# Loser-list compaction rewritten to shift packed words in place, with a new word layout and new prefix scans

A Trainium2 kernel in raw Bass, reviewed for correctness before it was run.

## The reference

~~~python
import numpy as np
import jax
import jax.numpy as jnp
def _softmax(x, axis=-1):
    return jax.nn.softmax(x, axis=axis)
def _gelu(x):
    return jax.nn.gelu(x, approximate=True)
def _silu(x):
    return jax.nn.silu(x)
def _sigmoid(x):
    return jax.nn.sigmoid(x)
def _layernorm(x, axis=-1, eps=1e-05):
    m = jnp.mean(x, axis=axis, keepdims=True)
    v = jnp.var(x, axis=axis, keepdims=True)
    return (x - m) / jnp.sqrt(v + eps)
def _scatter_add(tgt, idx, src, axis=0):
    return tgt.at[idx].add(src)
def _segment_sum(src, seg, n):
    return jax.ops.segment_sum(src, seg, n)
kernel_name = 'mk_gnn_preln_d1_gnn_r8_0cdbfd'
def setup_inputs(seed: int=0):
    np.random.seed(seed)
    _w = jnp.asarray
    def _rec_inputs():
        import jax
        import jax.numpy as jnp
        _gk = jax.random.key(seed)
        x = -0.0008691 + 1 * jax.random.normal(jax.random.fold_in(_gk, 1), (6250, 128), jnp.float32)
        _s = jax.random.randint(jax.random.fold_in(_gk, 2), (100000,), 0, 6250, jnp.int32)
        _d = jax.random.randint(jax.random.fold_in(_gk, 3), (100000,), 0, 6250, jnp.int32)
        _loop = jnp.arange(6250, dtype=jnp.int32)
        src = jnp.concatenate([_s, _d, _loop])
        dst = jnp.concatenate([_d, _s, _loop])
        _o = jnp.argsort(dst, stable=True)
        src = src[_o]
        dst = dst[_o]
        return (x, src, dst)
    x, src, dst = _rec_inputs()
    def _L0_gnn_setup():
        import jax, jax.numpy as jnp
        import numpy as np
        N_NODES = 1250
        N_EDGES = 80000
        IN_CH = 128
        OUT_CH = 128
        key = jax.random.key(seed)
        k1, k2, k3, k4 = jax.random.split(key, 4)
        x = jax.random.normal(k1, (N_NODES, IN_CH), dtype=jnp.float32)
        edge_index = jax.random.randint(k2, (2, N_EDGES), 0, N_NODES, dtype=jnp.int64)
        bound = 1.0 / np.sqrt(2 * IN_CH)
        W = jax.random.uniform(k3, (OUT_CH, 2 * IN_CH), dtype=jnp.float32, minval=-bound, maxval=bound)
        b = jax.random.uniform(k4, (OUT_CH,), dtype=jnp.float32, minval=-bound, maxval=bound)
        return {'x': x, 'W': W, 'b': b, 'edge_index': edge_index}
    _L0_gnn_all = _L0_gnn_setup()
    _L0_gnn_in = {k: v for k, v in _L0_gnn_all.items() if k in ('W', 'b')}
    del _L0_gnn_all
    return {'x': x, 'src': src, 'dst': dst, 'L0_gnn_W': _L0_gnn_in['W'], 'L0_gnn_b': _L0_gnn_in['b']}
def reference(x, src, dst, L0_gnn_W, L0_gnn_b):
    import jax
    import jax.numpy as jnp
    def _L0_gnn_ref(x, W, b, edge_index):
        import jax, jax.numpy as jnp
        import numpy as np
        N_NODES = 1250
        N_EDGES = 80000
        IN_CH = 128
        OUT_CH = 128
        src, dst = (edge_index[0], edge_index[1])
        x_i = x[dst]
        x_j = x[src]
        feat = jnp.concatenate([x_i, x_j - x_i], axis=-1)
        msg = feat @ W.T + b
        out = jax.ops.segment_max(msg, dst, num_segments=x.shape[0])
        return jnp.where(jnp.isfinite(out), out, 0.0)
    edge_index = jnp.stack([src, dst])
    h = jnp.maximum(_layernorm(x, axis=-1), 0.0)
    x = x + _L0_gnn_ref(h, L0_gnn_W, L0_gnn_b, edge_index)
    return x
_drawn_inputs = setup_inputs
def setup_inputs(seed=0):
    import zlib
    import numpy as np
    out = dict(_drawn_inputs(seed))
    spreads = {}
    factors = {}
    for name, (base, spread) in spreads.items():
        noise = np.random.default_rng([zlib.crc32(name.encode()), seed]).standard_normal(out[name].shape)
        drawn = base * np.exp(spread * noise) if base else spread * noise
        out[name] = jnp.asarray(drawn.astype(out[name].dtype))
    for name, factor in factors.items():
        out[name] = (out[name] * factor).astype(out[name].dtype)
    return out
~~~

## The kernel before

This version passed the check below.

Parts that the change does not touch are left out, as marked.

~~~python
import math
from contextlib import ExitStack
import concourse.bass as bass
from concourse import mybir
P = 128
F32 = mybir.dt.float32
BF16 = mybir.dt.bfloat16
I32 = mybir.dt.int32
I16 = mybir.dt.int16
U8 = mybir.dt.uint8
F8 = mybir.dt.float8e3
U32 = mybir.dt.uint32
ALU = mybir.AluOpType
ACT = mybir.ActivationFunctionType
AX = mybir.AxisListType
EPS = 1e-5
LOW = -(2.0 ** 126)
GROUP = 4
STEPS = 8
GATHERS = 4
SLOTS = 6
FLYING = 2
KS = 64
KM = 48
SPAN = 1792
PARTS = ((0, 15, 136), (15, 49, 368))
FIRST_CAP = 192
LEFT = FIRST_CAP - PARTS[0][2]
OHS, AHEAD = 8, 6
CHUNK = 481
CUTS = ((36, 400), (44, 472), (47, 496), (49, 504))
FINALS_FROM, FINALS_EVERY = 432, 8
LANDING, MARGIN, MOST_STEPS = 4.6, 1.5, 4
JOINS = 2
UNITS = ((0, 4), (4, 7), (7, 10), (10, 13))
PAD = 8190
MOST_AT_ONCE = 616
IS_LOSER = 8192
IS_SELF = -16384
NO_NODE = -9000.0
SPIKE = 1 << 17
J_AT = 14
SHIFT_AT = 20
def stages(h):
    a, z, _ = PARTS[h]
    return ((z - a) * KS + LEFT * h - 1).bit_length()
def signed(v):
    return v - (1 << 32) if v >= 1 << 31 else v
FLAG_PIECES, WORD_PIECES = 6, 5
EARLY_TREES = 6
TREES_FROM = 2
def window(g):
    per_tile, before, upto = 32.0 / 49, g // 2 * 4, min(g // 2 * 4 + 3, 48)
    low, high = per_tile * before, per_tile * upto
    first = max(0, math.floor(low - 2.75 * math.sqrt(low)))
    count = max(8, -(-(math.ceil(high + 2.75 * math.sqrt(high) + 2) - first) // 4) * 4)
    first = min(first, KM - count)
    return first, first + count
def last_halvings(g):
    first, end = window(g)
    n, left = (end - first) // 4, []
    while n > 2:
        n -= n // 2
        left.append(n)
    return left
def tree_pieces(g):
    first, end = window(g)
    half = (end - first) // 2 * 100
    costs = [0.17 + half * 0.00052, 0.17 + half * 0.00026]
    if g % 2 or g == 24:
        costs += [0.17 + n * 200 * 0.00052 for n in last_halvings(g)] + [0.4]
    return [("tree", c) for c in costs]
def schedule():
    pieces = [("lists", 11.0, 2.2), ("check", 1.1, 1.5), ("check", 1.9, 1.5), ("check", 1.9, 1.5)]
    pieces += [("sort", 1.42, 1.5)] * 21 + [("tiles", 2.3, 1.7)]
    pieces += [("flags", cost, 1.8) for cost in (2.05, 2.6, 2.5, 2.5, 1.4)]
    pieces += [("words", cost, 1.8) for cost in (6.0, 3.0, 1.2, 3.0)]
    trees = 0
    for i in range(stages(1)):
        long = i < stages(1) - 3
        pieces += [("move", 2.85 if long else 1.4, 1.5), ("move", 2.75 if long else 0.9, 1.5)]
        if TREES_FROM <= i < TREES_FROM + EARLY_TREES:
            pieces += [(name, cost, 1.6) for name, cost in tree_pieces(trees)]
            trees += 1
    pieces += [("list", 2.2, 1.4), ("verdict", 0.2, 1.3)]
    pieces += [("disorder", 0.8, 1.3)]
    for t in range(49):
        for r in range(4):
            pieces += [("round", (2.15, 1.65, 1.65, 1.65)[r], 1.26)]
        if trees < 25:
            pieces += [(name, cost, 1.3) for name, cost in tree_pieces(trees)]
            trees += 1
    first, total = PARTS[0][2], PARTS[0][2] + PARTS[1][2]
    finals = {FINALS_FROM + g * FINALS_EVERY: GROUP for g in range(CUTS[0][0] // GROUP)}
    now, issue, n, landed, done, listed, steps = 0.0, 0.0, 0, [], [], None, []
    for name, cost, gather in pieces:
        now += cost
        if name == "list":
# ... lines 99 to 122 left out
def edgeconv(nc, x, src, dst, W, b, out):
# ... lines 124 to 132 left out
    WIN = SPAN + hop + 1
    chk_p = 125
    chk_w = edges // chk_p
    CT = sum(c for _, _, c in PARTS)
# ... lines 137 to 147 left out
    near_table = nc.dram_tensor("near_table", (tiles * P, D), F32, kind="Internal").ap()
    running_max = nc.dram_tensor("running_max", (CT * P, D), F32, kind="Internal").ap()
    src_pad = nc.dram_tensor("src_pad", (edges + KS,), I32, kind="Internal").ap()
    winners = nc.dram_tensor("winners", (tiles, tiles * P), U8, kind="Internal").ap()
    turned = nc.dram_tensor("turned", (tiles * P,), F32, kind="Internal").ap()
# ... lines 153 to 158 left out
    with ExitStack() as ctx:
        def sb(name, shape, dt):
            return ctx.enter_context(nc.sbuf_tensor(name, shape, dt))
        def sem(name):
            return ctx.enter_context(nc.semaphore(name))
        near = sb("near", [P, tiles, 3, D], BF16)
        acc = sb("acc", [P, tiles * P], F32)
        base = sb("base", [P, tiles, D], F32)
        ohs = sb("ohs", [P, 9816], F32)
        hT = sb("hT", [P, tiles * P], F32)
        rows = sb("rows", [P, SLOTS * GATHERS, D], F32)
        maxima = sb("maxima", [P, 2, STEPS, D], F32)
        sorts_mem = sb("sorts_mem", [P, 2, KS, wide], I16)
        S0, S1 = sorts_mem[:, 0, :, :], sorts_mem[:, 1, :, :]
        k2 = sb("k2", [P, KM, wide], I16)
        M = sb("M", [P, tiles, wide], U8)
        idx = sb("idx", [P, CT], I32)
        fresh = sb("fresh", [P, CT], F32)
        iot16 = sb("iot16", [P, KS * 15], I16)
        nid = sb("nid", [P, tiles], I16)
        under = sb("under", [P, KM], I16)
        over = sb("over", [P, KM], I16)
        last_j = sb("last_j", [P, 1], F32)
        left_count = sb("left_count", [P, 1], F32)
        left_sb = sb("left", [P, LEFT], I32)
        left_real_sb = sb("left_real", [P, LEFT], F32)
        twice_mean = sb("twice_mean", [P, tiles], F32)
        var = sb("var", [P, tiles], F32)
        j_bias = sb("j_bias", [P, tiles], F32)
        lowest = sb("lowest", [P, 1], F32)
        one_step = sb("one_step", [P, 1], F32)
        std = sb("std", [P, tiles], F32)
        rstd = sb("rstd", [P, tiles], F32)
        shift = sb("shift", [P, tiles], F32)
        eps = sb("eps", [P, 1], F32)
        wT = sb("wT", [P, 2, D], F32)
# ... lines 195 to 197 left out
        unit = sb("unit", [P, P], BF16)
        zero_i = sb("zero_i", [1, KS], I32)
        part_i = sb("part_i", [P, 1], I32)
        tgt_i = sb("tgt_i", [P, 56], I32)
        off_i = sb("off_i", [P, tiles], I32)
        iota_f = sb("iota_f", [P, P], F32)
        part_f = sb("part_f", [P, 1], F32)
        tgt = sb("tgt", [P, 56], F32)
# ... lines 206 to 209 left out
        row_low = sb("row_low", [P, 1], F32)
        smp_i = sb("smp_i", [P, 4], I32)
        smp = sb("smp", [P, 4], F32)
        begin_f = sb("begin_f", [P, 1], F32)
# ... lines 214 to 234 left out
        hop_i = early_f[:, 1024:1152].bitcast(I32)
        iota_i = early_f[:, 1152:1280].bitcast(I32)
        x_nat = acc[:, :].rearrange("p (j d) -> p j d", d=D)
        y = [hT[:, i * 2400:(i + 1) * 2400].bitcast(BF16).rearrange("p (a k j) -> p a k j", a=2, k=KM) for i in range(2)]
# ... lines 239 to 241 left out
        oh_bytes += [ohs[:, i * tiles * P // 4:(i + 1) * tiles * P // 4].bitcast(U8) for i in range(OHS - 2)]
        oh = [one[:, :].bitcast(F8) for one in oh_bytes]
        win_i = ohs[:, 0:WIN].bitcast(I32)
        win = ohs[:, 0:WIN]
        L = ohs[:, 3072:3072 + tiles * KS].bitcast(I32).rearrange("p (j k) -> p j k", k=KS)
        chk_i = ohs[:, 6208:6208 + chk_w + 1].bitcast(I32)
        chk = ohs[:, 7868:7868 + chk_w + 1]
        stats = ohs[:, 9520:9520 + tiles * 6].rearrange("p (j c) -> p j c", c=6)
        prefix = [ohs[:, 0:960]]
        picks = [ohs[:, 1920:2880], ohs[:, 2416:4832]]
        e1 = [ohs[:, 960:1440].bitcast(I16), ohs[:, 4832:6048].bitcast(I16)]
        e2 = [ohs[:, 1440:1920].bitcast(I16), ohs[:, 6048:7264].bitcast(I16)]
        z_of_second = PARTS[1][1] - PARTS[1][0]
        loser_bits = e1[1][:, 0:KS * (z_of_second + 1)].rearrange("p (k j) -> p k j", k=KS)[:, :, 0:z_of_second]
        rows_f = rows[:, :, :].rearrange("p t d -> p (t d)")
        second_shift = ohs[:, 0:2416].bitcast(I32)
        words = [[rows_f[:, i * 1024:(i + 1) * 1024].bitcast(I32) for i in range(3)],
                 [ohs[:, 4832:7248].bitcast(I32), ohs[:, 7264:9680].bitcast(I32), ohs[:, 2416:4832].bitcast(I32)]]
        iot_s = rows_f[:, 0:KS * 15].bitcast(I32)
        rowsF = hT[:, :].rearrange("p (j d) -> p j d", d=D)
        ps = ctx.enter_context(nc.psum_tensor("ps", [P, 8 * 512], F32))
        def bank(i):
            return ps[:, i * 512:(i + 1) * 512]
        def run_at(n):
            return maxima[:, n // STEPS % 2, n % STEPS, :]
        wT_ps = bank(7)[:, 0:2 * D]
        count_ps = bank(7)[:, 256:257]
# ... lines 269 to 279 left out
        zero_set = sem("zero_set")
        iota_set = sem("iota_set")
        limits_set = sem("limits_set")
        dve_step = sem("dve_step")
# ... lines 284 to 361 left out
        def _(sp):
# ... lines 363 to 377 left out
            sp.wait_ge(base_pad_set, 1)
            sp.dma_start(base[0:most, :, :], x_rows[0:most, :, :]).then_inc(xs_in, 16)
            sp.dma_start(base[most:lastp, :, :], x_rows[most:lastp, :, :]).then_inc(xs_in, 16)
            sp.dma_start(base[lastp:P, 0:lastj, :], x[lastp * tiles:nodes, :][None, :, :]).then_inc(xs_in, 16)
            for g, (a, z) in enumerate(spans):
                sp.wait_ge(near_ready, g + 1)
# ... lines 384 to 394 left out
            def load(t):
# ... lines 396 to 402 left out
                stored[0] = max(stored[0], b + 1)
                sp.dma_start(oh_bytes[t % OHS], winners[t:t + 1, :].to_broadcast([P, tiles * P])).then_inc(bytes_in[t % OHS], 16)
            def maxima_store(i):
                sp.wait_ge(chain, (i + 1) * STEPS - (i == all_blocks - 1))
# ... lines 407 to 452 left out
        def _(act):
# ... lines 454 to 466 left out
            def normalise(g):
                act.wait_ge(rstd_ready, 1 if spans[g][1] <= halves[0][1] else 2)
                if g >= 2:
                    act.wait_ge(xT_made, g - 1)
# ... lines 471 to 506 left out
            for g, (a, z) in enumerate(spans):
                act.wait_ge(self_made, g + 1)
                nc.scalar.copy(base[:, a:z, :], bank(g % 3)[:, 0:(z - a) * D].rearrange("p (j d) -> p j d", d=D)).then_inc(base_ready, 1)
            for g, (a, z) in enumerate(spans):
                act.wait_ge(own_made, g + 1)
# ... lines 512 to 529 left out
            for j in range(a, z):
                last = nc.scalar.activation(numbers[:, LEFT + (j - a) * KS:LEFT + (j - a + 1) * KS], S1[:, :, j], ACT.Identity,
                                            bias=j_bias[:, j:j + 1])
            last.then_inc(numbers_ready, 1)
            act.wait_ge(losers_known, 1)
            nc.scalar.activation(picks[1][:, LEFT:at].rearrange("p (j k) -> p j k", k=KS),
                                 loser_bits.rearrange("p k j -> p j k"), ACT.Identity, bias=one_step[:, 0:1],
                                 scale=-float(1 << SHIFT_AT)).then_inc(stays_ready, 1)
            for g in range(EARLY_TREES):
                distances(g)
# ... lines 540 to 543 left out
        def edge_by_edge(pool):
            HALF = P // 2
            LOAD = 1024
# ... lines 547 to 595 left out
            pool.wait_ge(turned_out, 80)
            by_node = some[:, :, None].to_broadcast([P, tiles, D])
            nc.gpsimd.tensor_tensor(base[:, :, :], base[:, :, :], x_again[:, :, :], ALU.subtract)
            pool.drain()
            nc.gpsimd.tensor_tensor(base[:, :, :], base[:, :, :], by_node, ALU.mult)
            pool.drain()
            nc.gpsimd.tensor_tensor(base[:, :, :], base[:, :, :], x_again[:, :, :], ALU.add)
            pool.drain()
        @block.gpsimd
        def _(pool):
            nc.gpsimd.iota(hop_i[:, :], [[tiles, P]], base=0, channel_multiplier=0).then_inc(iota_set, 1)
            nc.gpsimd.iota(part_i[:, :], [[0, 1]], base=0, channel_multiplier=1).then_inc(iota_set, 1)
            nc.gpsimd.iota(iota_i[:, :], [[1, P]], base=0, channel_multiplier=0).then_inc(iota_set, 1)
            nc.gpsimd.iota(tgt_i[:, :], [[1, 56]], base=0, channel_multiplier=tiles).then_inc(iota_set, 1)
            nc.gpsimd.iota(off_i[:, :], [[-256, tiles]], base=0, channel_multiplier=0).then_inc(iota_set, 1)
            nc.gpsimd.memset(x_nat[:, full, :], 0.0).then_inc(x_pad_set, 1)
            nc.gpsimd.iota(iot_s, [[1, KS * 15]], base=1, channel_multiplier=0).then_inc(iota_set, 1)
            for q in range(1, len(closes)):
                if closes[q] > closes[q - 1]:
                    nc.gpsimd.memset(under[:, closes[q - 1]:closes[q]], 4 * sum(c <= closes[q - 1] for c in closes) - 1)
            for q in range(1, len(opens)):
                if opens[q] > opens[q - 1]:
                    nc.gpsimd.memset(over[:, opens[q - 1]:opens[q]], 4 * sum(c <= opens[q - 1] for c in opens) - 1)
# ... lines 619 to 629 left out
            def finals(a, z):
                cap = next(cap for cut, cap in CUTS if z <= cut)
                for j in range(a, z):
                    nc.gpsimd.indirect_dma_start(
                        rowsF[:, j, :], None, running_max[0:cap * P, :],
                        bass.IndirectOffsetOnAxis(end_row[:, j:j + 1], 0)).then_inc(final_in[j // GROUP], 16)
            def stored(blocks):
# ... lines 637 to 777 left out
        def _(dve):
# ... lines 779 to 783 left out
                dve.wait_ge(dve_step, own[0])
            V = nc.vector
            V.memset(base[96:P, lastj:tiles, :], 0.0).then_inc(base_pad_set, 1)
            V.memset(chk_i[:, chk_w:chk_w + 1], 1 << 14).then_inc(chk_pad_set, 1)
            then(V.memset(ones[:, :], 1.0))
            then(V.memset(eps[:, :], EPS))
            then(V.memset(lowest[:, :], -2.0 ** 32))
            then(V.memset(one_step[:, :], float(1 << SHIFT_AT)))
            then(V.memset(flags[:, :], 0.0))
            then(V.memset(deg[:, tiles:wide], 0.0))
            then(V.memset(S0[:, :, tiles:wide], PAD))
            V.memset(zero_i[:, :], 0).then_inc(zero_set, 1)
            dve.wait_ge(iota_set, 5)
            then(V.tensor_copy(hop_f[:, :], hop_i[:, :]))
            then(V.tensor_copy(part_f[:, :], part_i[:, :]))
            then(V.tensor_copy(iota_f[:, :], iota_i[:, :]))
            then(V.tensor_copy(off[:, :], off_i[:, :]))
            then(V.tensor_copy(tgt[:, :], tgt_i[:, :]))
            settled()
            V.tensor_scalar(ident[:, :], iota_f[:, :], part_f[:, 0:1], None, ALU.is_equal).then_inc(ident_set, 1)
            V.tensor_scalar(unit[:, :], iota_f[:, :], part_f[:, 0:1], -1.0, ALU.is_equal, ALU.mult).then_inc(ident_set, 1)
            dve.wait_ge(smp_in, 16)
            then(V.tensor_copy(smp[:, :], smp_i[:, :]))
# ... lines 807 to 809 left out
            then(V.tensor_scalar(past[:, :], tgt[:, :], float(nodes), float(edges), ALU.is_ge, ALU.mult))
            then(V.tensor_scalar(spike[:, :], part_f[:, :], -float(SPIKE), 1.0, ALU.mult, ALU.add))
            then(V.tensor_scalar(is_row[:, :], part_f[:, :], float(P - 1), None, ALU.is_lt))
            then(V.tensor_scalar(row_low[:, :], part_f[:, :], float(P - 1), LOW, ALU.is_equal, ALU.mult))
            settled()
            then(V.tensor_scalar(tgt[:, :], tgt[:, :], float(nodes - 1), None, ALU.min))
# ... lines 816 to 823 left out
            def statistics(h):
# ... lines 825 to 835 left out
                settled()
                V.scalar_tensor_tensor(var[:, at], var[:, at], 1.0 / D, std[:, at], ALU.mult, ALU.add).then_inc(var_ready, 1)
            def scales(h):
                at = slice(*halves[h])
                dve.wait_ge(std_ready, h + 1)
                then(V.reciprocal(rstd[:, at], std[:, at]))
                settled()
                V.scalar_tensor_tensor(shift[:, at], twice_mean[:, at], -0.5, rstd[:, at],
                                       ALU.mult, ALU.mult).then_inc(rstd_ready, 1)
            def find(a, z):
                for c in range(a, z, 8):
                    then(V.max_index(pos[:, c:c + 8], tgt[:, c:c + 8], win))
            def begins(h):
# ... lines 849 to 851 left out
                settled()
                then(V.scalar_tensor_tensor(start[:, at], start[:, at], begin_f[:, 0:1], past[:, at], ALU.add, ALU.max))
                settled()
                then(V.tensor_scalar(start[:, at], start[:, at], float(edges), 0.0, ALU.min, ALU.max))
                settled()
                a, z, _ = PARTS[h]
                V.tensor_copy(start_i[:, a:z], start[:, a:z]).then_inc(starts_ready, 1)
                then(V.tensor_tensor(deg[:, a:z], start[:, a + 1:z + 1], start[:, a:z], ALU.subtract))
            statistics(0)
            scales(0)
            then(V.tensor_scalar(has[:, 0:tiles], tgt_i[:, 0:tiles], float(nodes), None, ALU.is_ge))
            settled()
            then(V.scalar_tensor_tensor(nid[:, :], has[:, 0:tiles], NO_NODE, tgt_i[:, 0:tiles], ALU.mult, ALU.add))
            dve.wait_ge(iota_set, 6)
            then(V.tensor_copy(iot16[:, :], iot_s))
            dve.wait_ge(win_in, 16)
            then(V.tensor_copy(win, win_i))
            settled()
            find(0, 16)
            begins(0)
            statistics(1)
# ... lines 873 to 878 left out
            then(V.tensor_tensor(flags[:, 0:1], win[:, WIN - 1:WIN], tgt[:, tiles:wide], ALU.is_lt))
            settled()
            then(V.tensor_reduce(spare[:, 0:1], deg[:, :], AX.X, ALU.max))
            settled()
            then(V.tensor_scalar(flags[:, 1:2], spare[:, 0:1], float(KS), None, ALU.is_gt))
            then(V.memset(run_at(0), LOW))
            then(V.tensor_scalar(j_bias[:, :], iota_f[:, 0:tiles], float(1 << J_AT), float(IS_LOSER), ALU.mult, ALU.add))
            settled()
            def check():
                dve.wait_ge(chk_in, 32)
                then(V.tensor_copy(chk[0:chk_p, :], chk_i[0:chk_p, :]))
                yield
                settled()
                gap = chk_i[0:chk_p, 0:chk_w].bitcast(F32)
                then(V.scalar_tensor_tensor(gap, chk[0:chk_p, 1:chk_w + 1], 0.0, chk[0:chk_p, 0:chk_w],
                                            ALU.add, ALU.is_lt, accum_out=flags[0:chk_p, 2:3]))
                yield
                settled()
                then(V.scalar_tensor_tensor(gap, chk[0:chk_p, 1:chk_w + 1], 0.0, chk[0:chk_p, 0:chk_w],
                                            ALU.add, ALU.not_equal, accum_out=flags[0:chk_p, 3:4]))
                yield
            def columns(h):
                a, z, _ = PARTS[h]
                return a, z, (wide if z == tiles else z)
            def lists(h):
                a, z, q = columns(h)
                dve.wait_ge(list_in[h], 16 * (z - a))
                then(V.tensor_tensor(S1[:, :, a:q], iota_f[:, 0:KS, None].to_broadcast([P, KS, q - a]),
                                     deg[:, None, a:q].to_broadcast([P, KS, q - a]), ALU.is_ge))
                settled()
                then(V.scalar_tensor_tensor(S0[:, :, a:z], S1[:, :, a:z], float(PAD),
# ... lines 910 to 943 left out
            def tile_numbers():
# ... lines 945 to 947 left out
                settled()
                V.tensor_tensor(k2[:, :, :], S1[:, 0:KM, :], tiles_of, ALU.add).then_inc(k2_ready, 1)
                dve.wait_ge(k2_ready, 1)
            def loser_flags(h):
                a, z, q = columns(h)
                n = q - a
                S = S1[:, :, a:q]
                J = S0[:, :, a:q]
# ... lines 956 to 980 left out
                settled()
                then(V.tensor_tensor(eq[:, 0:o, :], eq[:, 0:o, :], far, ALU.max))
                then(V.tensor_scalar(J, S, P - 1, None, ALU.bitwise_and))
                yield
                settled()
                then(V.scalar_tensor_tensor(eq, J, float(P - 1), eq, ALU.is_equal, ALU.max))
                yield
                settled()
                real = z - a
                if h:
                    V.tensor_tensor(loser_bits, loser_bits, ne[:, :, 0:real], ALU.mult).then_inc(losers_known, 1)
                    yield
                    return
                lin = picks[h][:, LEFT * h:LEFT * h + real * KS].rearrange("p (j k) -> p k j", k=KS)
                for u, v in in_parts(0, KS, MOST_AT_ONCE // real):
                    then(V.tensor_tensor(lin[:, u:v, :], eq[:, u:v, 0:real], ne[:, u:v, 0:real], ALU.mult))
                yield
                settled()
                yield
            def first_words():
                a, z, _ = PARTS[0]
                n, at = z - a, (z - a) * KS
                pick, r = picks[0][:, 0:at], prefix[0][:, 0:at]
                settled()
                then(V.tensor_tensor_scan(r, pick, pick, 0.0, ALU.add, ALU.max))
                by_j = words[0][0][:, 0:at].rearrange("p (j k) -> p j k", k=KS)
                pick_by_j = pick.rearrange("p (j k) -> p j k", k=KS)
                sorted_by_j = S1[:, :, a:z].rearrange("p k j -> p j k")
                number_by_j = iota_f[:, a:z, None].to_broadcast([P, n, KS])
                for u, v in in_parts(0, n, MOST_AT_ONCE // KS):
                    then(V.scalar_tensor_tensor(by_j[:, u:v, :], pick_by_j[:, u:v, :], float(IS_LOSER), sorted_by_j[:, u:v, :],
                                                ALU.mult, ALU.add))
                settled()
                for u, v in in_parts(0, at):
                    then(V.scalar_tensor_tensor(words[0][1][:, u:v], r[:, u:v], -1.0, iot16[:, u:v], ALU.mult, ALU.add))
                for u, v in in_parts(0, n, MOST_AT_ONCE // KS):
                    then(V.scalar_tensor_tensor(by_j[:, u:v, :], number_by_j[:, u:v, :], float(1 << J_AT), by_j[:, u:v, :],
                                                ALU.mult, ALU.add))
                then(V.tensor_copy(tot[:, 1:n + 1], r[:, KS - 1:at:KS]))
                then(V.memset(tot[:, 0:1], 0.0))
                settled()
                for u, v in in_parts(0, at, 2 * MOST_AT_ONCE):
                    then(V.tensor_scalar(words[0][1][:, u:v], words[0][1][:, u:v], SHIFT_AT, None, ALU.logical_shift_left))
                then(V.tensor_tensor(has[:, 0:n], tot[:, 1:n + 1], tot[:, 0:n], ALU.is_gt))
                then(V.tensor_scalar(flags[:, 4:5], tot[:, n:n + 1], float(FIRST_CAP - 1), None, ALU.is_gt))
                then(V.tensor_scalar(end_f[:, a:z], tot[:, 1:n + 1], float(FIRST_CAP - 1), None, ALU.min))
                then(V.tensor_scalar(left_count[:, :], tot[:, n:n + 1], float(PARTS[0][2]), None, ALU.subtract))
                settled()
                for u, v in in_parts(0, at):
                    then(V.tensor_tensor(words[0][0][:, u:v], words[0][0][:, u:v], words[0][1][:, u:v], ALU.bitwise_or))
                then(V.tensor_tensor(cnt[:, 0:n], end_f[:, a:z], has[:, 0:n], ALU.mult))
                settled()
                then(V.scalar_tensor_tensor(end_row[:, a:z], cnt[:, 0:n], float(P), part_f[:, 0:1].to_broadcast([P, n]),
                                            ALU.mult, ALU.add))
            def second_words():
                a, z, _ = PARTS[1]
                n, at = z - a, (z - a) * KS + LEFT
                stays, shift = picks[1][:, 0:at], second_shift[:, 0:at]
                word, numbers = words[1][0], words[1][1]
                first = PARTS[0][2]
                step = float(1 << SHIFT_AT)
                then(V.tensor_scalar(stays[:, 0:LEFT], left_real_sb[:, :], -step, step, ALU.mult, ALU.add))
                then(V.tensor_copy(numbers[:, 0:LEFT], left_sb[:, :]))
                then(V.tensor_scalar(cnt[:, 0:n], iota_f[:, 1:n + 1], float(KS), LEFT - 2048.0, ALU.mult, ALU.add))
                dve.wait_ge(stays_ready, 1)
                settled()
                then(V.tensor_tensor_scan(shift, stays, lowest[:, 0:1].to_broadcast([P, at]), -2.0 ** 31, ALU.add, ALU.max))
                yield
                dve.wait_ge(numbers_ready, 1)
                settled()
                for u, v in in_parts(LEFT, at):
                    then(V.scalar_tensor_tensor(numbers[:, u:v], stays[:, u:v], -float(IS_LOSER) / step, numbers[:, u:v],
                                                ALU.mult, ALU.add))
                then(V.scalar_tensor_tensor(tot[:, 1:n + 1], shift[:, LEFT + KS - 1:at:KS], -1.0 / step, cnt[:, 0:n],
                                            ALU.mult, ALU.add))
                then(V.tensor_scalar(tot[:, 0:1], shift[:, LEFT - 1:LEFT], -1.0 / step, LEFT - 2048.0, ALU.mult, ALU.add))
                yield
                settled()
                then(V.tensor_tensor(has[:, 0:n], tot[:, 1:n + 1], tot[:, 0:n], ALU.is_gt))
                then(V.tensor_scalar(flags[:, 5:6], tot[:, n:n + 1], float(CT - first - 1), None, ALU.is_gt))
                for c, (cut, most_steps) in enumerate(CUTS[:-1]):
                    then(V.tensor_scalar(flags[:, 6 + c:7 + c], tot[:, cut - a:cut - a + 1], float(most_steps - first - 1), None,
                                         ALU.is_gt))
                for at_cut, (cut, most_steps) in zip([a] + [cut for cut, _ in CUTS], CUTS):
                    then(V.tensor_scalar(end_f[:, at_cut:cut], tot[:, at_cut - a + 1:cut - a + 1], float(first),
                                         float(most_steps - 1), ALU.add, ALU.min))
                yield
                for u, v in in_parts(0, at):
                    then(V.tensor_tensor(word[:, u:v], numbers[:, u:v], shift[:, u:v], ALU.bitwise_or))
                settled()
                then(V.tensor_tensor(cnt[:, 0:n], end_f[:, a:z], has[:, 0:n], ALU.mult))
                settled()
                then(V.scalar_tensor_tensor(end_row[:, a:z], cnt[:, 0:n], float(P), part_f[:, 0:1].to_broadcast([P, n]),
                                            ALU.mult, ALU.add))
                yield
            def in_parts(at, end, most=MOST_AT_ONCE):
                parts = -(-(end - at) // most)
                marks = [at + (end - at) * i // parts // 2 * 2 for i in range(parts)] + [end]
                return list(zip(marks, marks[1:]))
            def compact(h):
                a, z, _ = columns(h)
                T = (z - a) * KS + LEFT * h
                cap = PARTS[1][2] if h else FIRST_CAP
                for i in range(stages(h)):
                    one, two, off_word = words[h][i % 2], words[h][1 - i % 2], words[h][2]
                    d, bit = 1 << i, 1 << (SHIFT_AT + i)
                    mask = IS_LOSER | (2 * bit - (1 << SHIFT_AT))
                    step = 2 * d if 2 * d >= 2 * cap or i == stages(h) - 1 else 0
                    spots = [(s, min(s + cap, T)) for s in range(0, T, step)] if step else [(0, T)]
                    settled()
                    for s, e in spots:
                        top = min(e, T - d)
                        for u, v in in_parts(s, top, 2 * MOST_AT_ONCE) if top > s else ():
                            then(V.tensor_scalar(off_word[:, u + d:v + d], one[:, u + d:v + d], signed(mask),
                                                 signed(IS_LOSER | (bit & (1 << 31) - 1)), ALU.bitwise_and, ALU.bitwise_xor))
                            then(V.tensor_scalar(two[:, u:v], one[:, u + d:v + d], signed(~bit & (1 << 32) - 1), None,
                                                 ALU.bitwise_and))
                        if top < e:
                            then(V.tensor_copy(two[:, max(s, top):e], one[:, max(s, top):e]))
                    yield
                    settled()
                    for s, e in spots:
                        top = min(e, T - d)
                        for u, v in in_parts(s, top) if top > s else ():
                            then(V.copy_predicated(two[:, u:v], off_word[:, u + d:v + d], one[:, u:v]))
                    yield
            def loser_list(h):
                cap = PARTS[h][2]
                at = sum(c for _, _, c in PARTS[:h])
                done = words[h][stages(h) % 2]
                of_j, low = words[h][2][:, 0:cap], words[h][1 - stages(h) % 2][:, 0:cap]
                settled()
                then(V.tensor_scalar(low, done[:, 0:cap], IS_LOSER - 1, None, ALU.bitwise_and))
                then(V.tensor_scalar(of_j, done[:, 0:cap], J_AT, 63, ALU.logical_shift_right, ALU.bitwise_and))
                settled()
                then(V.tensor_tensor(fresh[:, at + 1:at + cap], of_j[:, 1:cap], of_j[:, 0:cap - 1], ALU.not_equal))
                if h:
                    then(V.tensor_scalar(fresh[:, at:at + 1], of_j[:, 0:1], last_j[:, 0:1], None, ALU.not_equal))
                else:
                    then(V.memset(fresh[:, at:at + 1], 1.0))
                    then(V.tensor_copy(last_j[:, :], of_j[:, cap - 1:cap]))
                    then(V.tensor_scalar(left_sb[:, :], done[:, cap:FIRST_CAP], (1 << SHIFT_AT) - 1 - IS_LOSER, None, ALU.bitwise_and))
                V.tensor_scalar(idx[:, at:at + cap], low, float(nodes - 1), None, ALU.min).then_inc(lists_ready[h], 1)
                settled()
                then(V.tensor_scalar(fresh[:, at:at + cap], fresh[:, at:at + cap], LOW, None, ALU.mult))
                if not h:
                    then(V.tensor_scalar(left_real_sb[:, :], iota_f[:, 0:LEFT], left_count[:, 0:1], None, ALU.is_lt))
                    settled()
                    then(V.scalar_tensor_tensor(left_sb[:, :], left_real_sb[:, :], float(IS_LOSER), left_sb[:, :], ALU.mult, ALU.add))
                dve.wait_ge(lists_ready[h], 1)
                settled()
            def chain_step(n):
                b, i = n // GATHERS, n // STEPS
                if n % GATHERS == 0:
                    dve.wait_ge(gathered[b % SLOTS], 16 * gathers_of(b))
# ... lines 1136 to 1139 left out
                if is_step(n):
                    V.scalar_tensor_tensor(run_at(n + 1), run_at(n), fresh[:, n:n + 1],
                                           rows[:, n % (SLOTS * GATHERS), :], ALU.add, ALU.max).then_inc(chain, 1)
            def tree(g):
                a, z = batches[g]
# ... lines 1145 to 1147 left out
                dve.wait_ge(y_made, z)
                then(V.tensor_tensor(mine[:, 0:n, 0:half, :], mine[:, 0:n, 0:half, :], mine[:, 0:n, half:2 * half, :], ALU.min))
                yield
                settled()
                if g >= 2:
                    dve.wait_ge(m_ready, g - g % 2)
                V.tensor_tensor(least[:, at:at + n, 0:quarter, :], mine[:, 0:n, 0:quarter, :], mine[:, 0:n, quarter:half, :],
                                ALU.min).then_inc(y_free, 1)
                yield
                if g % 2 or g == len(batches) - 1:
# ... lines 1158 to 1167 left out
                    V.scalar_tensor_tensor(M[:, a:z, :], least[:, 0:n, 0, :], float(P - 1), least[:, 0:n, 1, :],
                                           ALU.min, ALU.min).then_inc(m_ready, 1 + g % 2)
                    yield
            def verdict():
# ... lines 1172 to 1182 left out
            def dense_round(n):
# ... lines 1184 to 1190 left out
                if n >= rounds:
                    dve.wait_ge(max_done, n - rounds + 1)
                V.tensor_tensor(into, found[:, 0:z - a, 0:CHUNK], into, ALU.max).then_inc(max_done, 1)
            lists(0)
            for i in range(len(steps_of_sort)):
# ... lines 1196 to 1241 left out
            def join(g):
# ... lines 1243 to 1245 left out
                found = bank(g % 8)[:, 0:(z - a) * D].rearrange("p (j d) -> p j d", d=D)
                V.tensor_tensor(rowsF[:, a:z, :], found, rowsF[:, a:z, :], ALU.max).then_inc(joined, 1)
                dve.wait_ge(joined, g + 1)
                V.tensor_tensor(rowsF[:, a:z, :], rowsF[:, a:z, :], base[:, a:z, :], ALU.add).then_inc(final_ready, 1)
            for n in rest_steps:
                chain_step(n)
# ... lines 1252 to 1255 left out
def kernel(**inputs):
# ... lines 1257 to 1261 left out
    for name in ["x", "src", "dst", "L0_gnn_W", "L0_gnn_b"]:
        a = np.ascontiguousarray(inputs[name])
        arrays[f"in_{name}"] = a
        args.append(nc.dram_tensor(f"in_{name}", a.shape, mybir.dt.from_np(a.dtype), kind="ExternalInput").ap())
    args.append(nc.dram_tensor("out_x", inputs["x"].shape, F32, kind="ExternalOutput").ap())
# ... lines 1267 to 1269 left out
~~~

## The change

The change makes the step that gathers each partition's loser edges into a short list cheaper. The loser bit goes away: a word now holds 13 bits of source, 6 bits of tile number and 12 bits of shift, and only a loser gets a non-zero shift. Each stage then masks one shift bit and does one predicated copy that moves words left within the same buffer, instead of building a second buffer and clearing bits. The scans count the entries that stay directly, so the iota table and its copy are removed and the schedule's move costs are retuned.

~~~diff
--- before.py
+++ after.py
@@ -34,19 +34,17 @@
 JOINS = 2
 UNITS = ((0, 4), (4, 7), (7, 10), (10, 13))
 PAD = 8190
 MOST_AT_ONCE = 616
-IS_LOSER = 8192
 IS_SELF = -16384
 NO_NODE = -9000.0
 SPIKE = 1 << 17
-J_AT = 14
-SHIFT_AT = 20
+J_AT = 13
+SHIFT_AT = 19
+J_BIAS = 2
 def stages(h):
     a, z, _ = PARTS[h]
     return ((z - a) * KS + LEFT * h - 1).bit_length()
-def signed(v):
-    return v - (1 << 32) if v >= 1 << 31 else v
 FLAG_PIECES, WORD_PIECES = 6, 5
 EARLY_TREES = 6
 TREES_FROM = 2
 def window(g):
@@ -77,9 +75,9 @@
     pieces += [("words", cost, 1.8) for cost in (6.0, 3.0, 1.2, 3.0)]
     trees = 0
     for i in range(stages(1)):
         long = i < stages(1) - 3
-        pieces += [("move", 2.85 if long else 1.4, 1.5), ("move", 2.75 if long else 0.9, 1.5)]
+        pieces += [("move", 1.5 if long else 0.8, 1.5), ("move", 2.9 if long else 1.2, 1.5)]
         if TREES_FROM <= i < TREES_FROM + EARLY_TREES:
             pieces += [(name, cost, 1.6) for name, cost in tree_pieces(trees)]
             trees += 1
     pieces += [("list", 2.2, 1.4), ("verdict", 0.2, 1.3)]
@@ -173,9 +171,8 @@
         k2 = sb("k2", [P, KM, wide], I16)
         M = sb("M", [P, tiles, wide], U8)
         idx = sb("idx", [P, CT], I32)
         fresh = sb("fresh", [P, CT], F32)
-        iot16 = sb("iot16", [P, KS * 15], I16)
         nid = sb("nid", [P, tiles], I16)
         under = sb("under", [P, KM], I16)
         over = sb("over", [P, KM], I16)
         last_j = sb("last_j", [P, 1], F32)
@@ -184,9 +181,9 @@
         left_real_sb = sb("left_real", [P, LEFT], F32)
         twice_mean = sb("twice_mean", [P, tiles], F32)
         var = sb("var", [P, tiles], F32)
         j_bias = sb("j_bias", [P, tiles], F32)
-        lowest = sb("lowest", [P, 1], F32)
+        minus_one = sb("minus_one", [P, 1], F32)
         one_step = sb("one_step", [P, 1], F32)
         std = sb("std", [P, tiles], F32)
         rstd = sb("rstd", [P, tiles], F32)
         shift = sb("shift", [P, tiles], F32)
@@ -256,9 +253,8 @@
         rows_f = rows[:, :, :].rearrange("p t d -> p (t d)")
         second_shift = ohs[:, 0:2416].bitcast(I32)
         words = [[rows_f[:, i * 1024:(i + 1) * 1024].bitcast(I32) for i in range(3)],
                  [ohs[:, 4832:7248].bitcast(I32), ohs[:, 7264:9680].bitcast(I32), ohs[:, 2416:4832].bitcast(I32)]]
-        iot_s = rows_f[:, 0:KS * 15].bitcast(I32)
         rowsF = hT[:, :].rearrange("p (j d) -> p j d", d=D)
         ps = ctx.enter_context(nc.psum_tensor("ps", [P, 8 * 512], F32))
         def bank(i):
             return ps[:, i * 512:(i + 1) * 512]
@@ -608,9 +604,8 @@
             nc.gpsimd.iota(iota_i[:, :], [[1, P]], base=0, channel_multiplier=0).then_inc(iota_set, 1)
             nc.gpsimd.iota(tgt_i[:, :], [[1, 56]], base=0, channel_multiplier=tiles).then_inc(iota_set, 1)
             nc.gpsimd.iota(off_i[:, :], [[-256, tiles]], base=0, channel_multiplier=0).then_inc(iota_set, 1)
             nc.gpsimd.memset(x_nat[:, full, :], 0.0).then_inc(x_pad_set, 1)
-            nc.gpsimd.iota(iot_s, [[1, KS * 15]], base=1, channel_multiplier=0).then_inc(iota_set, 1)
             for q in range(1, len(closes)):
                 if closes[q] > closes[q - 1]:
                     nc.gpsimd.memset(under[:, closes[q - 1]:closes[q]], 4 * sum(c <= closes[q - 1] for c in closes) - 1)
             for q in range(1, len(opens)):
@@ -786,9 +781,9 @@
             V.memset(base[96:P, lastj:tiles, :], 0.0).then_inc(base_pad_set, 1)
             V.memset(chk_i[:, chk_w:chk_w + 1], 1 << 14).then_inc(chk_pad_set, 1)
             then(V.memset(ones[:, :], 1.0))
             then(V.memset(eps[:, :], EPS))
-            then(V.memset(lowest[:, :], -2.0 ** 32))
+            then(V.memset(minus_one[:, :], -1.0))
             then(V.memset(one_step[:, :], float(1 << SHIFT_AT)))
             then(V.memset(flags[:, :], 0.0))
             then(V.memset(deg[:, tiles:wide], 0.0))
             then(V.memset(S0[:, :, tiles:wide], PAD))
@@ -861,10 +856,8 @@
             scales(0)
             then(V.tensor_scalar(has[:, 0:tiles], tgt_i[:, 0:tiles], float(nodes), None, ALU.is_ge))
             settled()
             then(V.scalar_tensor_tensor(nid[:, :], has[:, 0:tiles], NO_NODE, tgt_i[:, 0:tiles], ALU.mult, ALU.add))
-            dve.wait_ge(iota_set, 6)
-            then(V.tensor_copy(iot16[:, :], iot_s))
             dve.wait_ge(win_in, 16)
             then(V.tensor_copy(win, win_i))
             settled()
             find(0, 16)
@@ -881,9 +874,9 @@
             then(V.tensor_reduce(spare[:, 0:1], deg[:, :], AX.X, ALU.max))
             settled()
             then(V.tensor_scalar(flags[:, 1:2], spare[:, 0:1], float(KS), None, ALU.is_gt))
             then(V.memset(run_at(0), LOW))
-            then(V.tensor_scalar(j_bias[:, :], iota_f[:, 0:tiles], float(1 << J_AT), float(IS_LOSER), ALU.mult, ALU.add))
+            then(V.tensor_scalar(j_bias[:, :], iota_f[:, 0:tiles], float(1 << J_AT), float(J_BIAS << J_AT), ALU.mult, ALU.add))
             settled()
             def check():
                 dve.wait_ge(chk_in, 32)
                 then(V.tensor_copy(chk[0:chk_p, :], chk_i[0:chk_p, :]))
@@ -1001,27 +994,22 @@
                 a, z, _ = PARTS[0]
                 n, at = z - a, (z - a) * KS
                 pick, r = picks[0][:, 0:at], prefix[0][:, 0:at]
                 settled()
-                then(V.tensor_tensor_scan(r, pick, pick, 0.0, ALU.add, ALU.max))
+                then(V.tensor_tensor_scan(r, pick, minus_one[:, 0:1].to_broadcast([P, at]), 0.0, ALU.add, ALU.add))
                 by_j = words[0][0][:, 0:at].rearrange("p (j k) -> p j k", k=KS)
-                pick_by_j = pick.rearrange("p (j k) -> p j k", k=KS)
                 sorted_by_j = S1[:, :, a:z].rearrange("p k j -> p j k")
-                number_by_j = iota_f[:, a:z, None].to_broadcast([P, n, KS])
+                number_by_j = iota_f[:, a + J_BIAS:z + J_BIAS, None].to_broadcast([P, n, KS])
                 for u, v in in_parts(0, n, MOST_AT_ONCE // KS):
-                    then(V.scalar_tensor_tensor(by_j[:, u:v, :], pick_by_j[:, u:v, :], float(IS_LOSER), sorted_by_j[:, u:v, :],
+                    then(V.scalar_tensor_tensor(by_j[:, u:v, :], number_by_j[:, u:v, :], float(1 << J_AT), sorted_by_j[:, u:v, :],
                                                 ALU.mult, ALU.add))
                 settled()
                 for u, v in in_parts(0, at):
-                    then(V.scalar_tensor_tensor(words[0][1][:, u:v], r[:, u:v], -1.0, iot16[:, u:v], ALU.mult, ALU.add))
-                for u, v in in_parts(0, n, MOST_AT_ONCE // KS):
-                    then(V.scalar_tensor_tensor(by_j[:, u:v, :], number_by_j[:, u:v, :], float(1 << J_AT), by_j[:, u:v, :],
-                                                ALU.mult, ALU.add))
-                then(V.tensor_copy(tot[:, 1:n + 1], r[:, KS - 1:at:KS]))
+                    then(V.scalar_tensor_tensor(words[0][1][:, u:v], r[:, u:v], -float(1 << SHIFT_AT), pick[:, u:v],
+                                                ALU.mult, ALU.mult))
+                then(V.scalar_tensor_tensor(tot[:, 1:n + 1], iota_f[:, 1:n + 1], float(KS), r[:, KS - 1:at:KS], ALU.mult, ALU.add))
                 then(V.memset(tot[:, 0:1], 0.0))
                 settled()
-                for u, v in in_parts(0, at, 2 * MOST_AT_ONCE):
-                    then(V.tensor_scalar(words[0][1][:, u:v], words[0][1][:, u:v], SHIFT_AT, None, ALU.logical_shift_left))
                 then(V.tensor_tensor(has[:, 0:n], tot[:, 1:n + 1], tot[:, 0:n], ALU.is_gt))
                 then(V.tensor_scalar(flags[:, 4:5], tot[:, n:n + 1], float(FIRST_CAP - 1), None, ALU.is_gt))
                 then(V.tensor_scalar(end_f[:, a:z], tot[:, 1:n + 1], float(FIRST_CAP - 1), None, ALU.min))
                 then(V.tensor_scalar(left_count[:, :], tot[:, n:n + 1], float(PARTS[0][2]), None, ALU.subtract))
@@ -1040,21 +1028,19 @@
                 first = PARTS[0][2]
                 step = float(1 << SHIFT_AT)
                 then(V.tensor_scalar(stays[:, 0:LEFT], left_real_sb[:, :], -step, step, ALU.mult, ALU.add))
                 then(V.tensor_copy(numbers[:, 0:LEFT], left_sb[:, :]))
-                then(V.tensor_scalar(cnt[:, 0:n], iota_f[:, 1:n + 1], float(KS), LEFT - 2048.0, ALU.mult, ALU.add))
+                then(V.tensor_scalar(cnt[:, 0:n], iota_f[:, 1:n + 1], float(KS), float(LEFT), ALU.mult, ALU.add))
                 dve.wait_ge(stays_ready, 1)
                 settled()
-                then(V.tensor_tensor_scan(shift, stays, lowest[:, 0:1].to_broadcast([P, at]), -2.0 ** 31, ALU.add, ALU.max))
-                yield
-                dve.wait_ge(numbers_ready, 1)
-                settled()
-                for u, v in in_parts(LEFT, at):
-                    then(V.scalar_tensor_tensor(numbers[:, u:v], stays[:, u:v], -float(IS_LOSER) / step, numbers[:, u:v],
-                                                ALU.mult, ALU.add))
+                then(V.tensor_tensor_scan(shift, stays, minus_one[:, 0:1].to_broadcast([P, at]), 0.0, ALU.add, ALU.max))
+                yield
+                settled()
+                for u, v in in_parts(0, at):
+                    then(V.scalar_tensor_tensor(word[:, u:v], stays[:, u:v], 0.0, shift[:, u:v], ALU.is_equal, ALU.mult))
                 then(V.scalar_tensor_tensor(tot[:, 1:n + 1], shift[:, LEFT + KS - 1:at:KS], -1.0 / step, cnt[:, 0:n],
                                             ALU.mult, ALU.add))
-                then(V.tensor_scalar(tot[:, 0:1], shift[:, LEFT - 1:LEFT], -1.0 / step, LEFT - 2048.0, ALU.mult, ALU.add))
+                then(V.tensor_scalar(tot[:, 0:1], shift[:, LEFT - 1:LEFT], -1.0 / step, float(LEFT), ALU.mult, ALU.add))
                 yield
                 settled()
                 then(V.tensor_tensor(has[:, 0:n], tot[:, 1:n + 1], tot[:, 0:n], ALU.is_gt))
                 then(V.tensor_scalar(flags[:, 5:6], tot[:, n:n + 1], float(CT - first - 1), None, ALU.is_gt))
@@ -1064,10 +1050,11 @@
                 for at_cut, (cut, most_steps) in zip([a] + [cut for cut, _ in CUTS], CUTS):
                     then(V.tensor_scalar(end_f[:, at_cut:cut], tot[:, at_cut - a + 1:cut - a + 1], float(first),
                                          float(most_steps - 1), ALU.add, ALU.min))
                 yield
+                dve.wait_ge(numbers_ready, 1)
                 for u, v in in_parts(0, at):
-                    then(V.tensor_tensor(word[:, u:v], numbers[:, u:v], shift[:, u:v], ALU.bitwise_or))
+                    then(V.tensor_tensor(word[:, u:v], word[:, u:v], numbers[:, u:v], ALU.bitwise_or))
                 settled()
                 then(V.tensor_tensor(cnt[:, 0:n], end_f[:, a:z], has[:, 0:n], ALU.mult))
                 settled()
                 then(V.scalar_tensor_tensor(end_row[:, a:z], cnt[:, 0:n], float(P), part_f[:, 0:1].to_broadcast([P, n]),
@@ -1080,54 +1067,43 @@
             def compact(h):
                 a, z, _ = columns(h)
                 T = (z - a) * KS + LEFT * h
                 cap = PARTS[1][2] if h else FIRST_CAP
+                word, moves = words[h][0], words[h][2]
                 for i in range(stages(h)):
-                    one, two, off_word = words[h][i % 2], words[h][1 - i % 2], words[h][2]
-                    d, bit = 1 << i, 1 << (SHIFT_AT + i)
-                    mask = IS_LOSER | (2 * bit - (1 << SHIFT_AT))
+                    d = 1 << i
                     step = 2 * d if 2 * d >= 2 * cap or i == stages(h) - 1 else 0
-                    spots = [(s, min(s + cap, T)) for s in range(0, T, step)] if step else [(0, T)]
+                    spots = [(s, min(s + cap, T - d)) for s in range(0, T - d, step)] if step else [(0, T - d)]
                     settled()
                     for s, e in spots:
-                        top = min(e, T - d)
-                        for u, v in in_parts(s, top, 2 * MOST_AT_ONCE) if top > s else ():
-                            then(V.tensor_scalar(off_word[:, u + d:v + d], one[:, u + d:v + d], signed(mask),
-                                                 signed(IS_LOSER | (bit & (1 << 31) - 1)), ALU.bitwise_and, ALU.bitwise_xor))
-                            then(V.tensor_scalar(two[:, u:v], one[:, u + d:v + d], signed(~bit & (1 << 32) - 1), None,
-                                                 ALU.bitwise_and))
-                        if top < e:
-                            then(V.tensor_copy(two[:, max(s, top):e], one[:, max(s, top):e]))
+                        for u, v in in_parts(s, e, 2 * MOST_AT_ONCE):
+                            then(V.tensor_scalar(moves[:, u:v], word[:, u + d:v + d], 1 << (SHIFT_AT + i), None, ALU.bitwise_and))
                     yield
                     settled()
                     for s, e in spots:
-                        top = min(e, T - d)
-                        for u, v in in_parts(s, top) if top > s else ():
-                            then(V.copy_predicated(two[:, u:v], off_word[:, u + d:v + d], one[:, u:v]))
+                        for u, v in in_parts(s, e):
+                            then(V.copy_predicated(word[:, u:v], moves[:, u:v], word[:, u + d:v + d]))
                     yield
             def loser_list(h):
                 cap = PARTS[h][2]
                 at = sum(c for _, _, c in PARTS[:h])
-                done = words[h][stages(h) % 2]
-                of_j, low = words[h][2][:, 0:cap], words[h][1 - stages(h) % 2][:, 0:cap]
-                settled()
-                then(V.tensor_scalar(low, done[:, 0:cap], IS_LOSER - 1, None, ALU.bitwise_and))
+                done, low, of_j = words[h][0], words[h][1][:, 0:cap], words[h][2][:, 0:cap]
+                settled()
+                then(V.tensor_scalar(low, done[:, 0:cap], (1 << J_AT) - 1, None, ALU.bitwise_and))
                 then(V.tensor_scalar(of_j, done[:, 0:cap], J_AT, 63, ALU.logical_shift_right, ALU.bitwise_and))
                 settled()
                 then(V.tensor_tensor(fresh[:, at + 1:at + cap], of_j[:, 1:cap], of_j[:, 0:cap - 1], ALU.not_equal))
                 if h:
                     then(V.tensor_scalar(fresh[:, at:at + 1], of_j[:, 0:1], last_j[:, 0:1], None, ALU.not_equal))
                 else:
                     then(V.memset(fresh[:, at:at + 1], 1.0))
                     then(V.tensor_copy(last_j[:, :], of_j[:, cap - 1:cap]))
-                    then(V.tensor_scalar(left_sb[:, :], done[:, cap:FIRST_CAP], (1 << SHIFT_AT) - 1 - IS_LOSER, None, ALU.bitwise_and))
+                    then(V.tensor_scalar(left_sb[:, :], done[:, cap:FIRST_CAP], (1 << SHIFT_AT) - 1, None, ALU.bitwise_and))
                 V.tensor_scalar(idx[:, at:at + cap], low, float(nodes - 1), None, ALU.min).then_inc(lists_ready[h], 1)
                 settled()
                 then(V.tensor_scalar(fresh[:, at:at + cap], fresh[:, at:at + cap], LOW, None, ALU.mult))
                 if not h:
                     then(V.tensor_scalar(left_real_sb[:, :], iota_f[:, 0:LEFT], left_count[:, 0:1], None, ALU.is_lt))
-                    settled()
-                    then(V.scalar_tensor_tensor(left_sb[:, :], left_real_sb[:, :], float(IS_LOSER), left_sb[:, :], ALU.mult, ALU.add))
                 dve.wait_ge(lists_ready[h], 1)
                 settled()
             def chain_step(n):
                 b, i = n // GATHERS, n // STEPS
~~~

## The check

The check is the build for the chip, then a run in the instruction-level simulator with its race detector on. The run must end, and the outputs must be finite and agree with the reference within bounds. The ways it can end:

A. it passes
B. a data race: two accesses to the same memory (SBUF, PSUM or DRAM) that nothing orders, a PSUM bank conflict among them
C. a semaphore race: a wait that different increments can meet, or an increment or clear that is not ordered with a wait and can change what the wait sees
D. deadlock or hang: instructions wait on each other for ever, whether the build finds the cycle, the simulator stops, or the run times out
E. NaN or inf turns up in an output or on the way
F. wrong values: finite, but they differ from the reference by more than the check allows
G. a read of memory that was never written or still holds another tile's data, or an access out of bounds
H. the build refuses the kernel: no space, an operand or instruction that the hardware rules do not allow, or a check of the builder such as low-precision accumulation
I. the chip stops the program with an error

## The review, before the run

**Word layout.** The source needs 13 bits (`PAD` is 8190). The tile field is at most 48 + 2 = 50, so a number is at most 50·8192 + 8190 = 417790, below 2^19. A self entry goes down to -16384, and `J_BIAS << J_AT` = 16384 keeps it non-negative. The largest shift is below 2232, and 2232·2^19 is about 1.17e9, below 2^31. Shifts are multiples of 2^19, so they are exact in fp32. Safe.

**Scans.** In part 0, `r` is the running loser count minus (t+1), so `-r` is the number of non-losers up to t. Multiplying by `pick` zeroes the shift of non-losers. `tot` = 64(j+1) + r is the cumulative loser count. In part 1 the state never goes negative, so `max` with -1 does nothing. `(stays == 0) * shift` is right, and the `-2048` offset is correctly dropped.

**Stale copies.** Shift bits are no longer cleared, so a left-behind copy can move again. Let loser k have shift s_k, non-decreasing in k. Before stage i its live copy sits at k + (s_k with its low i bits cleared).
- Suppose k stays at stage i, and a copy of m with bit i set sits 2^i to its right.
- For m > k the high parts differ by at least 2^i, which forces k ≥ m. For m < k the copy lies too far left.
- So no live word is overwritten. Only the tail past the count holds garbage, as before.

**Spots.** `d >= cap` gives single windows: part 0 has (0,192),(512,704) at i=8 and (0,192) at i=9. Part 1 has (0,368),(1024,1392) at i=9, (0,368) at i=10 and (0,184) at i=11. None is empty, and `moves` never exceeds its buffer.

**Aliases.** `words[1][0]` covers `loser_bits` (4832 onwards) and is now written earlier. That write follows `dve.wait_ge(stays_ready, 1)`, which ACT signals after reading the bits. `moves` covers `stays`, whose readers are settled before `compact`. Both stage counts, 10 and 12, are even, so the result already ended in `words[h][0]`.

**Semaphores.** `iota_set` now reaches 5, and the visible wait for 6 is gone. `numbers_ready` is still waited before the OR. Part 0 garbage has tile fields up to 16 and part 1's own entries, self entries apart, start at 17, so `last_j` still separates those.

**Least trusted: the second loop of `compact`.** `then(V.copy_predicated(word[:, u:v], moves[:, u:v], word[:, u + d:v + d]))` runs over several parts with no `settled()` between them.
- Part 0, i=0: `in_parts(0, 959)` gives (0,478),(478,959). The first reads word[1:479] and the second writes word[478:959], so both touch column 478.
- Part 0, i=7: the first reads 128:544 and the second writes 416:832, sharing 128 columns.
- Part 1, i=8: four parts; the first reads 256:750 and the second writes 494:988.

Ascending order gives the right values if each instruction reads before the next one writes. No semaphore states that order. The old version ping-ponged `one` and `two`, so no part wrote what another part read.

The rest of the kernel seems to guard exactly this hazard on the same engine. `dve.wait_ge(m_ready, g - g % 2)` appears to hold the next `least` write until DVE's own `M` instruction has read it. `check()` settles between two writes of `gap`. `tgt` is rewritten only after a `settled()` that follows its reader. The Trainium skill's page on VectorE perf modes says the drain is not a data-visibility fence. That measurement is about reads after writes, so write-after-read may be exempt; this is the main reason for doubt.

**Other doubts.** The partial overlap of input and output within one `copy_predicated` could be refused by the build. It is a two-input operation and reads ahead of its writes, so this is unlikely. New move costs shift the chain steps, but the waits go by step number.

Chances: A 0.37, B 0.49, C 0.02, D 0.03, E 0.01, F 0.04, G 0.01, H 0.03, I 0.00.

Forecast: B

## The result

The version failed with a data race.

~~~text
RaceCondition: Single-core race (core 0)
WRITE(rows) without proper synchronization with prior op READ(rows) which is DVE instruction #199, but this WRITE is only synchronized with DVE instructions through #198.
Prior Instruction I-6214 : DVE CopyPredicated wait:S[dve_step]>=181 out=[dt.int32@rows_set:[[3072, 128], [1, 478]]] in=[dt.int32@rows_set+2048:[[3072, 128], [1, 478]], dt.int32@rows_set+1:[[3072, 128], [1, 478]]]  update:S[dve_step]++1
Current Instruction I-6215 : DVE CopyPredicated out=[dt.int32@rows_set+478:[[3072, 128], [1, 481]]] in=[dt.int32@rows_set+2526:[[3072, 128], [1, 481]], dt.int32@rows_set+479:[[3072, 128], [1, 481]]]  update:S[dve_step]++1
~~~

## The repair

A later version passed the same check. Against the failing version:

~~~diff
--- before.py
+++ after.py
@@ -70,19 +70,19 @@
     return [("tree", c) for c in costs]
 def schedule():
     pieces = [("lists", 11.0, 2.2), ("check", 1.1, 1.5), ("check", 1.9, 1.5), ("check", 1.9, 1.5)]
     pieces += [("sort", 1.42, 1.5)] * 21 + [("tiles", 2.3, 1.7)]
     pieces += [("flags", cost, 1.8) for cost in (2.05, 2.6, 2.5, 2.5, 1.4)]
     pieces += [("words", cost, 1.8) for cost in (6.0, 3.0, 1.2, 3.0)]
     trees = 0
     for i in range(stages(1)):
         long = i < stages(1) - 3
-        pieces += [("move", 1.5 if long else 0.8, 1.5), ("move", 2.9 if long else 1.2, 1.5)]
+        pieces += [("move", 1.5, 1.5)] + [("move", 0.8, 1.5)] * 4 if long else [("move", 0.8, 1.5), ("move", 1.3, 1.5)]
         if TREES_FROM <= i < TREES_FROM + EARLY_TREES:
             pieces += [(name, cost, 1.6) for name, cost in tree_pieces(trees)]
             trees += 1
     pieces += [("list", 2.2, 1.4), ("verdict", 0.2, 1.3)]
     pieces += [("disorder", 0.8, 1.3)]
     for t in range(49):
         for r in range(4):
             pieces += [("round", (2.15, 1.65, 1.65, 1.65)[r], 1.26)]
         if trees < 25:
@@ -1072,23 +1072,26 @@
                 for i in range(stages(h)):
                     d = 1 << i
                     step = 2 * d if 2 * d >= 2 * cap or i == stages(h) - 1 else 0
                     spots = [(s, min(s + cap, T - d)) for s in range(0, T - d, step)] if step else [(0, T - d)]
                     settled()
                     for s, e in spots:
                         for u, v in in_parts(s, e, 2 * MOST_AT_ONCE):
                             then(V.tensor_scalar(moves[:, u:v], word[:, u + d:v + d], 1 << (SHIFT_AT + i), None, ALU.bitwise_and))
                     yield
-                    settled()
                     for s, e in spots:
                         for u, v in in_parts(s, e):
+                            settled()
                             then(V.copy_predicated(word[:, u:v], moves[:, u:v], word[:, u + d:v + d]))
-                    yield
+                            if not step:
+                                yield
+                    if step:
+                        yield
             def loser_list(h):
                 cap = PARTS[h][2]
                 at = sum(c for _, _, c in PARTS[:h])
                 done, low, of_j = words[h][0], words[h][1][:, 0:cap], words[h][2][:, 0:cap]
                 settled()
                 then(V.tensor_scalar(low, done[:, 0:cap], (1 << J_AT) - 1, None, ALU.bitwise_and))
                 then(V.tensor_scalar(of_j, done[:, 0:cap], J_AT, 63, ALU.logical_shift_right, ALU.bitwise_and))
                 settled()
                 then(V.tensor_tensor(fresh[:, at + 1:at + cap], of_j[:, 1:cap], of_j[:, 0:cap - 1], ALU.not_equal))
~~~

## Which parts matter

Each of these was run through the same check:

- only the part of the repair at lines 79 to 79 (from `pieces += [("move", 1.5 if long else 0.8, 1.5), ("move", 2.9 if long e`) of the failing version: was refused by the build ("StopIteration:  /   line 1243, in kernel: edgeconv(nc, *args) /   line 772, in edgeconv: @block.vector")
- only the part of the repair at lines 1081 to 1085 (from `settled()`) of the failing version: gave wrong values ("output 0 (6250, 128): relative error 6.518e-02 (under 2e-2 is asked for); farthest at (3378, 72): 1.4052371978759766 for 0.5822820663452148")

## Why

The fault is in the second loop of `compact`. It now moves words inside one buffer, with nothing between neighbouring parts:

`for u, v in in_parts(s, e):`
`then(V.copy_predicated(word[:, u:v], moves[:, u:v], word[:, u + d:v + d]))`

In a stage without windows, a part reads `d` columns past its own end, and those columns are the first that the next part writes. The old code read from `one` and `off_word` and wrote to `two`, so no part wrote what another part read. One `settled()` before the loop was enough then.

The message fits part 0, stage i=0. There T = 15·64 = 960 and d = 1, so the range is (0, 959). `in_parts` with 616 columns at most makes two parts, marked at 959 // 2 // 2 * 2 = 478. They are (0, 478) and (478, 959), of 478 and 481 columns. These are the counts printed for I-6214 and I-6215. The first input listed, at `rows_set+2048`, is `moves`, which is `words[0][2]`.

1. The `settled()` ahead of the loop becomes `wait:S[dve_step]>=181` on I-6214. The mask loop has one part here (959 is under 1232), so that wait most likely ends at this one mask instruction, #198.
2. I-6214, which is #199, reads columns 1 to 478.
3. I-6215 carries no wait and writes columns 478 to 958. It is ordered with DVE only through #198.

Column 478 is read by the first and written by the second with no semaphore between. Later unwindowed stages overlap more: at i=7 of part 0 the two parts share columns 416 to 543. The run stopped at the first pair.

The repair moves `settled()` inside the loop, directly before each `copy_predicated`. Each part then waits until every earlier `then` instruction of DVE has completed, its reads included. This is a real order, so it cures the race and does not merely quiet the checker. The windowed stages have one part per window, and no window reads columns that another window writes, so they did not need the extra waits.

The other lines concern the interleaving. The new `yield` after each part makes an unwindowed stage yield five times in part 1: once for the mask and four times for the copies. Ranges from 2231 down to 1976 columns all give four parts. The changed line in `schedule()` lists the same five pieces for the nine long stages, and two for each of the last three.

The runs of parts agree with this.
- The schedule line alone asks for 9·5 + 3·2 = 51 moves from a generator that yields 24 times, and the build stopped with `StopIteration`.
- The `compact` lines alone reached the value comparison, so the reported race was gone. The schedule then listed only 24 of the 51 pieces. If the driver advances one yield per piece, compaction stops during i=4, and unfinished words give the error of 6.518e-02. The driver lines are left out, so that step is inferred.

The evidence suggests a smaller repair: put `settled()` inside the loop, keep the two old yields and leave the schedule line alone. Not run. It would keep the piece count right, though the listed costs might be a little low (2.9 for four copies, where the repair lists 4·0.8 = 3.2).

No run shows whether values would have been wrong without the wait.

## On a chip

Nothing shown settles whether a chip would give wrong values. The Trainium skill's page on VectorE perf modes reports stale data for a read after a write between two unsynchronised Vector instructions and says the drain is no data-visibility fence, but it gives no measurement of a write after a read, which is the case here. The parts run in ascending order on one in-order queue, so harm may be unlikely, but no wait in the failing code guarantees it.

A second question is separate from the race. In the stages without windows each `copy_predicated` writes columns that it also reads, and no wait between instructions orders that. The same page measures a `tensor_copy` with such an overlap going wrong in a 2-port mode. Nothing shown says whether `copy_predicated` can run in one, and the repair keeps this overlap.

## The review in hindsight

The forecast was right and named the reported pair before the run. The deciding step was to expand `in_parts(0, 959)` into "(0,478),(478,959)" and compare the shifted read of the first part with the write of the second: "both touch column 478". Setting the new in-place copy against the old ping-pong of `one` and `two` showed why the single `settled()` had been enough before.

The choice between A and B rested on whether the detector counts a write after a read on the same engine. The review judged that from the kernel's own habits, such as the `settled()` ahead of the rewrite of `tgt`, and still left 0.37 on a pass, mainly because the skill page's measurement behind its warning is about reads after writes. The detector does count it. The proof that no live word is overwritten is consistent with the repaired version, which keeps the same word layout and the same moves and passes.

## What to carry to other kernels

When a two-buffer step becomes an in-place one, expand the split into parts with real numbers and compare each part's read range, shift included, with the write ranges of the other parts. Check separately whether a single instruction's output overlaps its own input, since a wait between parts does not cover that. Program order on one engine did not satisfy the race detector for a write after a read; a wait on the earlier instruction's increment did. Where a generator's yields are paired with a static list of pieces, change both together: one alone broke the build, the other alone gave wrong values.
